# Rebalanced step schedule for the fused attention and MoE block: earlier softmax reciprocals, lagged GELU sum on GpSimd, and the output step split in two

A Trainium2 kernel in raw Bass, reviewed for correctness before it was run.

## The reference

~~~python
import numpy as np
import jax
import jax.numpy as jnp
def _softmax(x, axis=-1):
    return jax.nn.softmax(x, axis=axis)
def _gelu(x):
    return jax.nn.gelu(x, approximate=True)
def _silu(x):
    return jax.nn.silu(x)
def _sigmoid(x):
    return jax.nn.sigmoid(x)
def _layernorm(x, axis=-1, eps=1e-05):
    m = jnp.mean(x, axis=axis, keepdims=True)
    v = jnp.var(x, axis=axis, keepdims=True)
    return (x - m) / jnp.sqrt(v + eps)
def _scatter_add(tgt, idx, src, axis=0):
    return tgt.at[idx].add(src)
def _segment_sum(src, seg, n):
    return jax.ops.segment_sum(src, seg, n)
kernel_name = 'mk_early_fusion_d1_tok_img512_r4_6033d2'
def setup_inputs(seed: int=0):
    np.random.seed(seed)
    _w = jnp.asarray
    def _rec_inputs():
        import jax
        import jax.numpy as jnp
        _rk = jax.random.key(seed)
        x = -0.000147625 + 0.999875 * jax.random.normal(jax.random.fold_in(_rk, 1), (64, 3, 224, 224), jnp.float32)
        txt = 0.00355565 + 0.408319 * jax.random.normal(jax.random.fold_in(_rk, 2), (64, 128, 128), jnp.float32)
        return (x, txt)
    x, txt = _rec_inputs()
    def _L0_tok_setup():
        import jax, jax.numpy as jnp
        import numpy as np
        N_PATCHES = 8
        PATCH = 28
        C = 3
        IN_D = C * PATCH * PATCH
        HID = 128
        SEQ = N_PATCHES * N_PATCHES + 1
        def _positional_embedding(seq_len, dim):
            i = np.arange(seq_len)[:, None].astype(np.float32)
            j = np.arange(dim)[None, :].astype(np.float32)
            ang = i / np.power(100000.0, j / dim)
            pe = np.where(j % 2 == 0, np.sin(ang), np.cos(ang))
            return jnp.asarray(pe, dtype=jnp.float32)
        key = jax.random.key(seed)
        k1, k2, k3, k4 = jax.random.split(key, 4)
        B = 64
        X = jax.random.normal(k1, (B, C, 224, 224), dtype=jnp.float32)
        bound = 1.0 / np.sqrt(IN_D)
        W = jax.random.uniform(k2, (HID, IN_D), minval=-bound, maxval=bound, dtype=jnp.float32)
        b = jax.random.uniform(k3, (HID,), minval=-bound, maxval=bound, dtype=jnp.float32)
        class_token = jax.random.uniform(k4, (1, HID), dtype=jnp.float32)
        pos_embed = _positional_embedding(SEQ, HID)
        return {'X': X, 'W': W, 'b': b, 'class_token': class_token, 'pos_embed': pos_embed}
    _L0_tok_all = _L0_tok_setup()
    _L0_tok_in = {k: v for k, v in _L0_tok_all.items() if k in ('W', 'b', 'class_token', 'pos_embed')}
    del _L0_tok_all
    def _L0_attn_setup():
        import jax, jax.numpy as jnp
        import numpy as np
        NUM_HEADS = 8
        NUM_GROUPS = 32
        EPS = 0.0001
        def group_norm(x, scale, bias):
            b, l, c = x.shape
            xg = x.reshape(b, l, NUM_GROUPS, c // NUM_GROUPS)
            mean = jnp.mean(xg, axis=(1, 3), keepdims=True)
            var = jnp.var(xg, axis=(1, 3), keepdims=True)
            xg = (xg - mean) * jax.lax.rsqrt(var + EPS)
            return xg.reshape(b, l, c) * scale + bias
        key = jax.random.key(seed)
        ks = jax.random.split(key, 6)
        bs, L, C = (4, 256, 128)
        hf = C // NUM_HEADS
        x = jax.random.normal(ks[0], (bs, L, C), dtype=jnp.float32)
        W_qkv = jax.random.normal(ks[1], (C, C * 2), dtype=jnp.float32) * (1.0 / C)
        gn_qkv_scale = jnp.ones((C * 2,), dtype=jnp.float32)
        gn_qkv_bias = jnp.zeros((C * 2,), dtype=jnp.float32)
        rel_emb = jax.random.normal(ks[2], (hf * 2, 2 * L - 1), dtype=jnp.float32) * (1.0 / hf)
        gn_out_scale = jnp.ones((C,), dtype=jnp.float32)
        gn_out_bias = jnp.zeros((C,), dtype=jnp.float32)
        return {'x': x, 'W_qkv': W_qkv, 'gn_qkv_scale': gn_qkv_scale, 'gn_qkv_bias': gn_qkv_bias, 'rel_emb': rel_emb, 'gn_out_scale': gn_out_scale, 'gn_out_bias': gn_out_bias}
    _L0_attn_all = _L0_attn_setup()
    _L0_attn_in = {k: v for k, v in _L0_attn_all.items() if k in ('W_qkv', 'gn_qkv_scale', 'gn_qkv_bias', 'rel_emb', 'gn_out_scale', 'gn_out_bias')}
    del _L0_attn_all
    def _L0_ffn_setup():
        import jax, jax.numpy as jnp
        import numpy as np
        K = 2
        key = jax.random.key(seed)
        ks = jax.random.split(key, 6)
        B, T, d, E, dff = (2, 512, 128, 8, 512)
        x = jax.random.normal(ks[0], (B, T, d), dtype=jnp.float32)
        Wg = jax.random.normal(ks[1], (d, E), dtype=jnp.float32) * 0.02
        W1 = jax.random.normal(ks[2], (E, d, dff), dtype=jnp.float32) * 0.02
        b1 = jnp.zeros((E, dff), dtype=jnp.float32)
        W2 = jax.random.normal(ks[3], (E, dff, d), dtype=jnp.float32) * 0.02
        b2 = jnp.zeros((E, d), dtype=jnp.float32)
        return {'x': x, 'Wg': Wg, 'W1': W1, 'b1': b1, 'W2': W2, 'b2': b2}
    _L0_ffn_all = _L0_ffn_setup()
    _L0_ffn_in = {k: v for k, v in _L0_ffn_all.items() if k in ('Wg', 'W1', 'b1', 'W2', 'b2')}
    del _L0_ffn_all
    return {'x': x, 'txt': txt, 'L0_tok_W': _L0_tok_in['W'], 'L0_tok_b': _L0_tok_in['b'], 'L0_tok_class_token': _L0_tok_in['class_token'], 'L0_tok_pos_embed': _L0_tok_in['pos_embed'], 'L0_attn_W_qkv': _L0_attn_in['W_qkv'], 'L0_attn_gn_qkv_scale': _L0_attn_in['gn_qkv_scale'], 'L0_attn_gn_qkv_bias': _L0_attn_in['gn_qkv_bias'], 'L0_attn_rel_emb': _L0_attn_in['rel_emb'], 'L0_attn_gn_out_scale': _L0_attn_in['gn_out_scale'], 'L0_attn_gn_out_bias': _L0_attn_in['gn_out_bias'], 'L0_ffn_Wg': _L0_ffn_in['Wg'], 'L0_ffn_W1': _L0_ffn_in['W1'], 'L0_ffn_b1': _L0_ffn_in['b1'], 'L0_ffn_W2': _L0_ffn_in['W2'], 'L0_ffn_b2': _L0_ffn_in['b2']}
def reference(x, txt, L0_tok_W, L0_tok_b, L0_tok_class_token, L0_tok_pos_embed, L0_attn_W_qkv, L0_attn_gn_qkv_scale, L0_attn_gn_qkv_bias, L0_attn_rel_emb, L0_attn_gn_out_scale, L0_attn_gn_out_bias, L0_ffn_Wg, L0_ffn_W1, L0_ffn_b1, L0_ffn_W2, L0_ffn_b2):
    import jax
    import jax.numpy as jnp
    def _L0_tok_ref(X, W, b, class_token, pos_embed):
        import jax, jax.numpy as jnp
        import numpy as np
        N_PATCHES = 8
        PATCH = 28
        C = 3
        IN_D = C * PATCH * PATCH
        HID = 128
        SEQ = N_PATCHES * N_PATCHES + 1
        def _positional_embedding(seq_len, dim):
            i = np.arange(seq_len)[:, None].astype(np.float32)
            j = np.arange(dim)[None, :].astype(np.float32)
            ang = i / np.power(100000.0, j / dim)
            pe = np.where(j % 2 == 0, np.sin(ang), np.cos(ang))
            return jnp.asarray(pe, dtype=jnp.float32)
        B = X.shape[0]
        patches = X.reshape(B, C, N_PATCHES, PATCH, N_PATCHES, PATCH)
        patches = patches.transpose(0, 2, 4, 1, 3, 5).reshape(B, N_PATCHES * N_PATCHES, IN_D)
        tokens = jnp.einsum('bpi,hi->bph', patches, W) + b
        cls = jnp.broadcast_to(class_token[None, :, :], (B, 1, HID))
        tokens = jnp.concatenate([cls, tokens], axis=1)
        return tokens * pos_embed[None, :, :]
    def _L0_attn_ref(x, W_qkv, gn_qkv_scale, gn_qkv_bias, rel_emb, gn_out_scale, gn_out_bias):
        import jax, jax.numpy as jnp
        import numpy as np
        NUM_HEADS = 8
        NUM_GROUPS = 32
        EPS = 0.0001
        def group_norm(x, scale, bias):
            b, l, c = x.shape
            xg = x.reshape(b, l, NUM_GROUPS, c // NUM_GROUPS)
            mean = jnp.mean(xg, axis=(1, 3), keepdims=True)
            var = jnp.var(xg, axis=(1, 3), keepdims=True)
            xg = (xg - mean) * jax.lax.rsqrt(var + EPS)
            return xg.reshape(b, l, c) * scale + bias
        bs, L, C = x.shape
        hf = C // NUM_HEADS
        qkv = x @ W_qkv
        qkv = group_norm(qkv, gn_qkv_scale, gn_qkv_bias)
        qkv = qkv.reshape(bs, L, NUM_HEADS, hf * 2).transpose((0, 2, 3, 1))
        q = qkv[:, :, :hf // 2]
        k = qkv[:, :, hf // 2:hf]
        v = qkv[:, :, hf:]
        rel_idx = jnp.arange(L)[:, None] - jnp.arange(L)[None, :] + (L - 1)
        rpe = rel_emb[:, rel_idx]
        rpe_q = rpe[:hf // 2]
        rpe_k = rpe[hf // 2:hf]
        rpe_v = rpe[hf:]
        logits = jnp.einsum('bhdi,bhdj->bhij', q, k) + jnp.einsum('bhdi,dij->bhij', q, rpe_k) + jnp.einsum('bhdi,dij->bhij', k, rpe_q)
        attn = jax.nn.softmax(logits, axis=3).astype(jnp.float32)
        wv = jnp.einsum('bhij,bhdj->bhdi', attn, v)
        wve = jnp.einsum('bhij,dij->bhdi', attn, rpe_v)
        out = (wv + wve).transpose((0, 3, 1, 2)).reshape(bs, L, C)
        return group_norm(out, gn_out_scale, gn_out_bias)
    def _L0_ffn_ref(x, Wg, W1, b1, W2, b2):
        import jax, jax.numpy as jnp
        import numpy as np
        K = 2
        logits = jnp.einsum('btd,de->bte', x, Wg)
        probs = jax.nn.softmax(logits, axis=-1)
        top_p, _top_i = jax.lax.top_k(probs, K)
        top_p = top_p / jnp.sum(top_p, axis=-1, keepdims=True)
        b2_sum = jnp.sum(b2, axis=0)
        out = jnp.zeros_like(x)
        for i in range(K):
            w_in = x * top_p[..., i:i + 1]
            h = jax.nn.gelu(jnp.einsum('btd,edf->ebtf', w_in, W1) + b1[:, None, None, :], approximate=False)
            out = out + jnp.einsum('ebtf,efd->btd', h, W2) + b2_sum
        return out
    h = _L0_tok_ref(x, L0_tok_W, L0_tok_b, L0_tok_class_token, L0_tok_pos_embed)
    h = jnp.concatenate([h, txt], axis=1)
    h = h + _L0_attn_ref(_layernorm(h, axis=-1), L0_attn_W_qkv, L0_attn_gn_qkv_scale, L0_attn_gn_qkv_bias, L0_attn_rel_emb, L0_attn_gn_out_scale, L0_attn_gn_out_bias)
    h = h + _L0_ffn_ref(_layernorm(h, axis=-1), L0_ffn_Wg, L0_ffn_W1, L0_ffn_b1, L0_ffn_W2, L0_ffn_b2)
    return h
_drawn_inputs = setup_inputs
def setup_inputs(seed=0):
    import zlib
    import numpy as np
    out = dict(_drawn_inputs(seed))
    spreads = {'L0_attn_gn_qkv_scale': (1.0, 0.2),
     'L0_attn_gn_qkv_bias': (0.0, 0.1),
     'L0_attn_gn_out_scale': (1.0, 0.2),
     'L0_attn_gn_out_bias': (0.0, 0.1),
     'L0_ffn_b1': (0.0, 0.1),
     'L0_ffn_b2': (0.0, 0.1)}
    factors = {}
    for name, (base, spread) in spreads.items():
        noise = np.random.default_rng([zlib.crc32(name.encode()), seed]).standard_normal(out[name].shape)
        drawn = base * np.exp(spread * noise) if base else spread * noise
        out[name] = jnp.asarray(drawn.astype(out[name].dtype))
    for name, factor in factors.items():
        out[name] = (out[name] * factor).astype(out[name].dtype)
    return out
~~~

## The kernel before

This version passed the check below.

Parts that the change does not touch are left out, as marked.

~~~python
from contextlib import ExitStack
import concourse.bass as bass
from concourse import mybir
F32 = mybir.dt.float32
F32R = mybir.dt.float32r
BF16 = mybir.dt.bfloat16
ACT = mybir.ActivationFunctionType
ALU = mybir.AluOpType
AX = mybir.AxisListType.X
P = 128
B, C_IN, IMG = 64, 3, 224
NP_, PATCH = 8, 28
NPATCH = NP_ * NP_
ROWS = C_IN * PATCH
TXT = 128
L = 1 + NPATCH + TXT
PAIRS = B // 2
T2 = 2 * L
H, HD, DK = 8, 16, 8
BH = 2 * H
OCT = 25
LP = 8 * OCT
GRP = 4
NG = (OCT + GRP - 1) // GRP
JC = [(0, 128), (128, L - 128)]
E, FF = 8, 512
NF = E * FF // P
RING = 4
LAG = 3
GT = [(0, 97), (97, 97), (194, 96), (290, 96)]
GO = [0, 97, L, L + 96]
GW = 97
LN_EPS, GN_EPS = 1e-5, 1e-4
NB0 = 4
NT0 = B // NB0
PARTS0 = 4
CO = {}
_at = 0
for _n, _w in (("ident", P), ("ones", P), ("g8", P), ("g4", P), ("mask_bh", BH), ("mask_r", 8), ("mask_q", 8),
               ("place", 112 + HD + 112)):
    CO[_n] = (_at, _w)
    _at += _w
NCONST = _at
EARLY = "txt mean1 var1 inv1 bc1 proj gmean gvar gaff glo qs0 qs1 sel0 sel1 sel2".split()
OUTPUT = "w2t otr ocopy".split()
SCHEDULE = (
    "c sel3 c sel4 c qs2 sel5 c sel6 c qs3 sel7 c vt0 hkeep max0 c max1 c max2 c mrow c vt1 scores pv0 pv1 rel "
    "place0 txt c place1 mean1 c c omean var1 c ovar c inv1 oaff c bc1 oh2 c proj c mean2 gmean c c var2 gvar c "
    "inv2 gaff c bc2 c glo c gate c gate2 c c top c c bcast w2t xin w2t sel0 w2t qs0 a otr sel1 a ocopy hres qs1 sel2 a"
).split()
AHEAD = SCHEDULE.count("a")
assert SCHEDULE.count("c") + AHEAD == NF and SCHEDULE.count("w2t") == LAG and AHEAD <= LAG
MAX_FILLS = {"max0": range(4), "max1": range(4, 8), "max2": range(8, 13)}
def is_first(t):
    return isinstance(t, int) and t == 0
def resident(nc, ctx):
    sb = lambda n, s: ctx.enter_context(nc.sbuf_tensor(n, s, F32))
    return dict(
        con=sb("con", [P, NCONST]),
        wq_z=sb("wq_z", [P, 192]),
        wk_z=sb("wk_z", [P, 192]),
        wv_s=sb("wv_s", [P, P]),
        vec=sb("vec", [P, 16]),
        pos_s=sb("pos_s", [P, 1 + NPATCH]),
        wg_s=sb("wg_s", [P, E]),
        b1_s=sb("b1_s", [P, NF]),
        b2_s=sb("b2_s", [P, E]),
        rv=sb("rv", [P, (LP + P) * HD]),
        w2_s=sb("w2_s", [P, NF, P]),
        t1=sb("t1", [P, 2 * LP]),
        const_in=ctx.enter_context(nc.semaphore("const_in")))
N_CONST = 16 * (15 + 8)
def patch_embed(nc, a, tok_scratch, R):
    with ExitStack() as ctx:
        sb = lambda n, s, d=F32: ctx.enter_context(nc.sbuf_tensor(n, s, d))
        sem = lambda n: ctx.enter_context(nc.semaphore(n))
# ... lines 77 to 82 left out
        ps = [ctx.enter_context(nc.psum_tensor(f"tok_ps{i}", [P, 512], F32)) for i in range(2)]
        zeroed, w_in, w_hi_ready, w_ready = sem("zeroed"), sem("w_in"), sem("w_hi_ready"), sem("w_ready")
        tok_copied, hi_ready, lo_ready, part_used = (
            sem(n_) for n_ in "tok_copied hi_ready lo_ready part_used".split())
        x_in = [sem(f"x_in{i}") for i in range(2)]
        tok_out = [sem(f"tok_out{i}") for i in range(2)]
        block = ctx.enter_context(nc.Block())
        QS = PATCH // PARTS0
# ... lines 91 to 117 left out
        @block.gpsimd
        def _(pool):
            for x in (wt_hi, wt_lo, xh, xl):
                nc.gpsimd.memset(x[64:P, :, :].bitcast(F32), 0.0).then_inc(zeroed, 1)
            vec = R["vec"]
            for dst, src in [(R["con"][:, :], a["consts"]), (R["wq_z"][:, 64:128], a["wq"]), (R["wk_z"][:, 64:128], a["wk"]),
# ... lines 124 to 126 left out
                             (R["b2_s"][:, :], a["b2"]), (R["w2_s"][:, :, :], a["w2"]), (R["rv"][:, :], a["rel_v"])]:
                pool.dma_start(dst, src).then_inc(R["const_in"], 16)
            for r in range(8):
                c0 = 126 - r
                pool.dma_start(R["t1"][r:P - 7 + r:8, 0:2 * L - 1], a["rel_rev"][:, c0:c0 + 2 * L - 1]).then_inc(R["const_in"], 16)
        @block.tensor
        def _(pe):
# ... lines 134 to 147 left out
        def _(act):
# ... lines 149 to 151 left out
            def copy_tokens(k, slot):
                act.wait_ge(part_used, k * (2 * PARTS0) + (slot + 2) * PARTS0)
                act.wait_ge(tok_out[slot], k * 16 + 16)
                nc.scalar.activation(tok[:, slot, :], ps[slot][:, 0:n], ACT.Copy).then_inc(tok_copied, 1)
            def split(k, slot, before_last):
                act.wait_ge(x_in[slot], (k + 1) * (16 * C_IN * NB0))
                for q in range(PARTS0):
# ... lines 159 to 183 left out
def fused_block(nc, txt, w1, tok_scratch, out, R):
    with ExitStack() as ctx:
        sb = lambda n, s, d=F32: ctx.enter_context(nc.sbuf_tensor(n, s, d))
        sem = lambda n: ctx.enter_context(nc.semaphore(n))
        con, wq_z, wk_z, wv_s, vec, pos_s, wg_s, b1_s, b2_s, rv, w2_s, t1 = (
            R[n] for n in "con wq_z wk_z wv_s vec pos_s wg_s b1_s b2_s rv w2_s t1".split())
        K = {n: con[:, a:a + w] for n, (a, w) in CO.items()}
# ... lines 191 to 231 left out
        bank = [ctx.enter_context(nc.psum_tensor(f"bank{i}", [P, 512], F32)) for i in range(8)]
        zb, yb, lg, pv, misc = bank[0:2], bank[2], bank[3:5], bank[5:7], bank[7]
        LN = {"1": (misc, e1, e2, rs1, rs1_t), "2": (pv[0], t1, t2, rs2, rs2_t)}
# ... lines 235 to 239 left out
        S = {n: sem(n) for n in names}
# ... lines 241 to 244 left out
        GS, GB, OS, OB, BT, CL = vec[:, 0:4], vec[:, 4:8], vec[:, 8:9], vec[:, 9:10], vec[:, 10:11], vec[:, 11:12]
        V2 = lambda t: t[:, 0:T2]
        block = ctx.enter_context(nc.Block())
        def turn(attend, mlp, end, n, late, early):
            f, ahead, w = AHEAD, 0, NF - LAG
            for s in SCHEDULE:
# ... lines 251 to 265 left out
                elif late is not None:
                    attend(s, late)
        def turns(eng, attend, mlp, end, setup=lambda: None):
            for s in EARLY:
                attend(s, 0)
# ... lines 271 to 276 left out
        def ring_wait(eng, sem_, f, n):
            if f >= RING or not is_first(n):
                eng.wait_ge(sem_, n * NF + f - RING + 1)
        @block.sync
        def _(sp):
            def tokens(t):
                sp.dma_start(tok[:, :, :], tok_scratch[:, bass.ds(t * 2, 2), :]).then_inc(S["tok_in"], 16)
                sp.dma_start(txt_s[:, :, :], txt[bass.ds(t * 2, 2), :, :].rearrange("b t c -> t b c")).then_inc(S["tok_in"], 16)
            def store(n):
                sp.wait_ge(S["os_ready"], n * 2 + 4)
# ... lines 287 to 306 left out
        def _(pe):
            mm = nc.tensor.matmul
            def w2_step(f, n):
                if f == 0:
                    pe.wait_ge(S["os_ready"], n * 2 + 2)
                pe.wait_ge(S["hs_done"], n * NF + f + 1)
                mm(yb[:, 0:T2], w2_s[:, f, :], gelu1[:, f % RING, :], start=(f == 0), stop=(f == NF - 1)).then_inc(S["w2_done"], 1)
            def mlp(f, n):
                if f == 0:
                    pe.wait_ge(S["xh_done"], n + 1)
                if f >= 2 or not is_first(n):
                    pe.wait_ge(S["g_done"], n * (2 * NF) + 2 * (f - 2) + 1)
                z = zb[f % 2][:, 0:T2]
                w = slice(f * P, (f + 1) * P)
# ... lines 321 to 325 left out
                if f >= LAG:
                    w2_step(f - LAG, n)
            def end(s, n, f):
                if s == "w2t":
                    w2_step(f, n)
# ... lines 331 to 356 left out
            def attend(s, t):
# ... lines 358 to 384 left out
                elif s == "gmean":
                    pe.wait_ge(S["mv_ready"], t * 4 + 4)
                    mm(lg[1][:, 0:4], g8, mv[:, :, 0], start=True, stop=True).then_inc(S["gmean"], 1)
                elif s == "gvar":
                    pe.wait_ge(S["gspread"], t + 1)
                    mm(lg[1][:, 0:4], g8, gst[:, 3, :], start=True, stop=True).then_inc(S["gvar"], 1)
                elif s[:3] == "sel":
                    part = int(s[3])
# ... lines 393 to 409 left out
                elif s[:3] == "max":
                    if s == "max0":
                        pe.wait_ge(S["q_spread"], t * 4 + 2)
                    for i in MAX_FILLS[s]:
# ... lines 414 to 419 left out
                        m.then_inc(S["max_ready"], 1)
                elif s == "mrow":
                    pe.wait_ge(S["max_done"], t * 13 + 13)
                    pe.wait_ge(S["v_copied"], t * 4 + 2)
                    nc.tensor.transpose(misc[0:OCT, 0:P], mx[:, 0:OCT], ident).then_inc(S["mx_t"], 1)
                elif s == "vt1":
                    pe.wait_ge(S["mt_ready"], t + 1)
                    transpose_v(1, t)
                elif s == "scores":
                    pe.wait_ge(S["q_spread"], t * 4 + 4)
                    i = 0
                    for g in range(NG):
                        octs = range(g * GRP, min(OCT, (g + 1) * GRP))
                        for c, (j0, jn) in enumerate(JC):
                            pe.wait_ge(S["max_done"], t * 13 + 12 + i) if i < 2 else pe.wait_ge(S["exp_done"], t * 14 + i - 1)
                            ps = lg[(1 + i) % 2]
# ... lines 436 to 441 left out
                            for o in octs:
# ... lines 443 to 447 left out
                                m = mm(part, pick_o[0:32 + OCT, o:o + 1].broadcast_to([32 + OCT, jn]), mt[0:32 + OCT, :],
                                       start=False, stop=(o == octs[-1]))
                            m.then_inc(S["scores"], 1)
                            i += 1
                elif s in ("pv0", "pv1"):
                    b = int(s[2])
                    pe.wait_ge(S["exp_done"], t * 14 + 14)
                    pe.wait_ge(S["v_copied"], t * 4 + 2 + 2 * b)
                    for hh in range(H):
                        for c, (j0, jn) in enumerate(JC):
                            m = mm(pv[b][:, hh // 4 * 256:hh // 4 * 256 + LP], v_pad[0:jn, c, hh, :],
                                   pr[c][0:jn, :, H * b + hh, :], start=(hh == 0 and c == 0), stop=False,
                                   skip_group_check=True)
                    m.then_inc(S["pv_done"], 1)
                elif s == "rel":
                    for g in range(NG):
                        octs = range(g * GRP, min(OCT, (g + 1) * GRP))
                        if g >= 2:
                            pe.wait_ge(S["wm_done"], t * NG + g - 1)
                        ps = lg[(1 + g) % 2]
                        for o in octs:
                            part = ps[:, (o - octs[0]) * P:(o - octs[0] + 1) * P]
                            mm(part, rv[:, (8 * o + P) * HD:(8 * o + P) * HD + P], pr[0][:, o, :, :], start=True, stop=False)
                            m = mm(part, rv[0:JC[1][1], 8 * o * HD:8 * o * HD + P], pr[1][0:JC[1][1], o, :, :],
                                   start=False, stop=True)
                        m.then_inc(S["rel_ready"], 1)
                elif s in ("place0", "place1"):
                    b = int(s[5])
                    pe.wait_ge(S["wm_done"], t * NG + NG)
                    for hh in range(H):
                        m = mm(pv[b][:, hh // 4 * 256:hh // 4 * 256 + LP], K["place"][:, 112 - 16 * hh:112 - 16 * hh + P],
                               pr[0][:, :, H * b + hh, :], start=False, stop=(hh == H - 1), skip_group_check=True)
                    m.then_inc(S["pv_ready"], 1)
                elif s == "omean":
                    pe.wait_ge(S["omv"], t * 2 + 2)
                    mm(pv[0][:, 0:2], g4, mv_o[:, :, 0], start=True, stop=True).then_inc(S["omean"], 1)
                elif s == "ovar":
                    pe.wait_ge(S["ospread"], t + 1)
                    mm(pv[0][:, 0:2], g4, gst_o[:, 3, 0:2], start=True, stop=True).then_inc(S["ovar"], 1)
                elif s == "gate":
                    pe.wait_ge(S["x2"], t + 1)
                    for k, a in enumerate(GO):
                        m = mm(pv[0][0:GW, 8 * k:8 * k + 8], t2[:, a:a + GW], wg_s[:, :], start=True, stop=True)
                    m.then_inc(S["logits"], 1)
                elif s == "top":
                    pe.wait_ge(S["p1_ready"], t + 1)
                    nc.tensor.transpose(pv[0][0:8, 0:GW], ep[0:GW, :], ident[0:GW, 0:GW]).then_inc(S["ep_tr"], 1)
                elif s == "bcast":
                    pe.wait_ge(S["ep_copied"], t + 1)
                    broadcast(pv[0], 8, 0, ep_t[:, :])
                    broadcast(pv[1], 8, 4, ep_t[:, :]).then_inc(S["bcast_ready"], 1)
            pe.wait_ge(S["const_in"], N_CONST)
            pe.wait_ge(S["setup_dve"], 15)
            turns(pe, attend, mlp, end, lambda: pe.wait_ge(S["w1_split"], 4))
        @block.vector
        def _(dve):
            v = nc.vector
            def carry_wait(k):
                v.memset(wait_slot[:, k:k + 1], 0.0)
            def mlp(f, n):
                dve.wait_ge(S["z_ready"], n * NF + f + 1)
                ring_wait(dve, S["hs_done"], f, n)
                v.tensor_tensor(gelu2[:, f % RING, :], zb[f % 2][:, 0:T2], ratio[:, :], ALU.mult).then_inc(S["z2_done"], 1)
            def end(s, n, _f):
                if s == "otr":
                    dve.wait_ge(S["w2_done"], n * NF + NF)
                    dve.wait_ge(S["hres_done"], n + 1)
                    v.tensor_tensor(hres[:, :], yb[:, 0:T2], hres[:, :], ALU.add).then_inc(S["ot_ready"], 1)
                elif s == "ocopy":
                    dve.wait_ge(S["o_t"], n + 1)
                    dve.wait_ge(S["out_done"], n * 64 + 64)
                    v.tensor_copy(o_s[0:GW, 0:2, :], yb[0:GW, 0:2 * P].rearrange("p (k c) -> p k c", k=2)).then_inc(S["os_ready"], 1)
                    v.tensor_copy(o_s[0:96, 2:4, :], yb[0:96, 2 * P:4 * P].rearrange("p (k c) -> p k c", k=2)).then_inc(S["os_ready"], 1)
            def layernorm(s, k, t):
                src = h[:, :, :].rearrange("p b l -> p (b l)") if k == "1" else h2[:, :]
                ps, delta, sq, rs, rs_t = LN[k]
                if s == "mean":
                    dve.wait_ge(S["mean" + k], t + 1)
                    v.tensor_tensor(V2(delta), src, ps[:, 0:T2], ALU.subtract).then_inc(S["delta" + k], 1)
                    dve.wait_ge(S["delta" + k], t + 1)
                    v.tensor_tensor(V2(sq), V2(delta), V2(delta), ALU.mult).then_inc(S["square" + k], 1)
                elif s == "var":
                    dve.wait_ge(S["var" + k], t + 1)
                    v.tensor_scalar(rs[0:GW, 0:4], ps[0:GW, 0:4], LN_EPS, None, ALU.add).then_inc(S["vareps" + k], 1)
                elif s == "inv":
                    dve.wait_ge(S["rstd_tr" + k], t + 1)
# ... lines 534 to 536 left out
                    v.tensor_tensor(V2(sq), V2(delta), ps[:, 0:T2], ALU.mult).then_inc(S["x" + k], 1)
            def group_spread(m, stats, gs, psum, ready, tmp, done, t):
                gm, dm, d2, spread = (gs[:, i, 0:m] for i in range(4))
                dve.wait_ge(ready, t + 1)
                v.tensor_copy(gm, psum)
                v.tensor_tensor(dm, stats[:, 0:m, 0], psum, ALU.subtract).then_inc(tmp, 1)
                dve.wait_ge(tmp, t * 2 + 1)
                v.tensor_tensor(d2, dm, dm, ALU.mult).then_inc(tmp, 1)
                dve.wait_ge(tmp, t * 2 + 2)
                v.tensor_tensor(spread, d2, stats[:, 0:m, 1], ALU.add).then_inc(done, 1)
            def group_affine(m, gs, rstd, part, done, scale, bias, t):
                gm, _, d2, _, rs, sc, bi = (gs[:, i, 0:m] for i in range(7))
                dve.wait_ge(rstd, t + 1)
                v.tensor_tensor(sc, scale, rs, ALU.mult).then_inc(part, 1)
                dve.wait_ge(part, t * 2 + 1)
                v.tensor_tensor(d2, gm, sc, ALU.mult).then_inc(part, 1)
                dve.wait_ge(part, t * 2 + 2)
                v.tensor_tensor(bi, bias, d2, ALU.subtract).then_inc(done, 1)
            def attend(s, t):
                if s == "txt":
                    dve.wait_ge(S["tok_in"], t * 32 + 32)
                    if not is_first(t):
                        dve.wait_ge(S["h_kept"], t)
                    v.scalar_tensor_tensor(out=h[:, :, 1:1 + NPATCH], in0=tok[:, :, :], scalar=BT,
                                           in1=pos_s[:, 1:].unsqueeze(1).broadcast_to([P, 2, NPATCH]),
                                           op0=ALU.add, op1=ALU.mult).then_inc(S["h_ready"], 1)
                    dve.wait_ge(S["txt_t"], t + 1)
                    v.tensor_copy(h[:, :, 1 + NPATCH:], misc[:, 0:2 * P].rearrange("p (b l) -> p b l", b=2)).then_inc(S["h_ready"], 1)
                elif s in ("mean1", "mean2"):
                    layernorm("mean", s[4], t)
                elif s in ("var1", "var2"):
                    layernorm("var", s[3], t)
                elif s in ("inv1", "inv2"):
                    layernorm("inv", s[3], t)
                elif s in ("bc1", "bc2"):
                    layernorm("bc", s[2], t)
                elif s == "proj":
                    dve.wait_ge(S["qk_ready"], t + 1)
                    v.bn_stats(st[:, 0, :], misc[:, 0:L]).then_inc(S["bn"], 1)
# ... lines 576 to 581 left out
                    for k in range(4):
                        v.bn_aggr(mv[:, k, :], st[:, k, :]).then_inc(S["mv_ready"], 1)
                elif s == "gmean":
                    group_spread(4, mv, gst, lg[1][:, 0:4], S["gmean"], S["gtmp"], S["gspread"], t)
                elif s == "gvar":
                    dve.wait_ge(S["gvar"], t + 1)
                    v.tensor_scalar(gst[:, 4, :], lg[1][:, 0:4], GN_EPS, None, ALU.add).then_inc(S["gve"], 1)
                elif s == "gaff":
                    group_affine(4, gst, S["grstd"], S["affine_part"], S["affine"], GS, GB, t)
                elif s == "glo":
                    dve.wait_ge(S["norm"], t * 6 + 4)
                    for x, lo, hi in ((e1[:, 0:L], q_lo, q_hi), (e1[:, LP:LP + L], k_lo, k_hi)):
# ... lines 594 to 597 left out
                        bh = 2 * (i % 8)
                        dve.wait_ge(S["sel_ready"], t * 16 + i + 1)
                        v.tensor_tensor(a_bd[i // 8][:, :, bh:bh + 2, :].rearrange("p o b r -> p b o r"),
                                        lg[i % 2][:, :].rearrange("p (b x) -> p b x", b=2)[:, :, 0:LP].rearrange("p b (o r) -> p b o r", r=8),
                                        K["mask_q"].unsqueeze(1).unsqueeze(1).broadcast_to([P, 2, OCT, 8]),
                                        ALU.mult).then_inc(S["sel_done"], 1)
                elif s[:3] == "max":
                    for i in MAX_FILLS[s]:
                        dve.wait_ge(S["max_ready"], t * 13 + i + 1)
                        w = 2 if 2 * i + 1 < OCT else 1
                        v.tensor_reduce(mx[:, 2 * i:2 * i + w], lg[i % 2][:, :].rearrange("p (k x) -> p k x", k=2)[:, 0:w, 0:L],
                                        AX, ALU.max).then_inc(S["max_done"], 1)
                elif s == "mrow":
                    dve.wait_ge(S["mx_t"], t + 1)
                    v.tensor_scalar(mt[0:OCT, :], misc[0:OCT, 0:P], -1.0, None, ALU.mult).then_inc(S["mt_hi"], 1)
                    dve.wait_ge(S["mt_hi"], t + 1)
                    v.scalar_tensor_tensor(out=mt[32:32 + OCT, :], in0=misc[0:OCT, 0:P], scalar=-1.0, in1=mt[0:OCT, :],
                                           op0=ALU.mult, op1=ALU.subtract).then_inc(S["mt_ready"], 1)
                elif s == "rel":
                    for g in range(NG):
                        w = min(OCT, (g + 1) * GRP) - g * GRP
                        dve.wait_ge(S["rel_ready"], t * NG + g + 1)
                        v.tensor_tensor(pr[0][:, g * GRP:g * GRP + w, :, :].rearrange("p o b r -> p (o b) r"),
                                        lg[(1 + g) % 2][:, 0:w * P].rearrange("p (x r) -> p x r", r=8),
                                        K["mask_r"].unsqueeze(1).broadcast_to([P, w * BH, 8]), ALU.mult).then_inc(S["wm_done"], 1)
                elif s in ("place0", "place1"):
                    b = int(s[5])
                    bs = slice(b * L, (b + 1) * L)
                    dve.wait_ge(S["pv_ready"], t * 2 + b + 1)
                    halves = ((0, 0, 64), (256, 64, 0))
                    for a, n_, d_ in halves:
                        v.reciprocal(t2[n_:n_ + 64, bs], pv[b][d_:d_ + 64, a:a + L]).then_inc(S["rec_done"], 1)
                    for k, (a, n_, _) in enumerate(halves):
                        dve.wait_ge(S["rec_done"], t * 4 + 2 * b + k + 1)
                        v.tensor_tensor(t1[n_:n_ + 64, bs], pv[b][n_:n_ + 64, a:a + L], t2[n_:n_ + 64, bs],
                                        ALU.mult).then_inc(S["o_part"], 1)
                    dve.wait_ge(S["o_part"], t * 4 + 2 * b + 2)
                    v.bn_stats(st_o[:, b, :], t1[:, bs]).then_inc(S["obn"], 1)
                    dve.wait_ge(S["obn"], t * 2 + b + 1)
                    carry_wait(1 + b)
                    v.bn_aggr(mv_o[:, b, :], st_o[:, b, :]).then_inc(S["omv"], 1)
                elif s == "omean":
                    group_spread(2, mv_o, gst_o, pv[0][:, 0:2], S["omean"], S["otmp"], S["ospread"], t)
                elif s == "ovar":
                    dve.wait_ge(S["ovar"], t + 1)
                    v.tensor_scalar(gst_o[:, 4, 0:2], pv[0][:, 0:2], GN_EPS, None, ALU.add).then_inc(S["ove"], 1)
                elif s == "oaff":
                    group_affine(2, gst_o, S["orstd"], S["oaff_part"], S["oaffine"],
                                 OS.broadcast_to([P, 2]), OB.broadcast_to([P, 2]), t)
                elif s == "oh2":
                    for b in range(2):
                        dve.wait_ge(S["onorm"], t * 2 + b + 1)
                        bs = slice(b * L, (b + 1) * L)
                        v.tensor_tensor(h2[:, bs], h2[:, bs], t2[:, bs], ALU.add).then_inc(S["h2_ready"], 1)
                elif s == "gate":
                    dve.wait_ge(S["logits"], t + 1)
                    carry_wait(3)
                    for k in range(4):
                        v.max(top8[0:GW, k, :], pv[0][0:GW, 8 * k:8 * k + 8]).then_inc(S["top_done"], 1)
                    dve.wait_ge(S["top_done"], t * 4 + 4)
                    v.tensor_tensor(dl[0:GW, 0:4], top8[0:GW, :, 1], top8[0:GW, :, 0], ALU.subtract).then_inc(S["dl_ready"], 1)
                elif s == "gate2":
                    dve.wait_ge(S["e_ready"], t + 1)
                    v.tensor_scalar(dl[0:GW, 4:8], ep[0:GW, 0:4], 1.0, None, ALU.add).then_inc(S["e1_ready"], 1)
                    dve.wait_ge(S["e1_ready"], t + 1)
                    v.reciprocal(ep[0:GW, 4:8], dl[0:GW, 4:8]).then_inc(S["p1_ready"], 1)
                elif s == "top":
                    dve.wait_ge(S["ep_tr"], t + 1)
                    v.tensor_copy(ep_t[:, 0:GW], pv[0][0:8, 0:GW]).then_inc(S["ep_copied"], 1)
                elif s == "bcast":
                    dve.wait_ge(S["bcast_ready"], t + 1)
                    v.tensor_tensor(V2(t1), V2(t2), pv[1][:, 0:T2], ALU.mult).then_inc(S["xp_done"], 1)
                elif s == "xin":
                    if not is_first(t):
                        dve.wait_ge(S["z2_done"], t * NF)
                    v.tensor_copy(ratio[:, :], pv[0][:, 0:T2]).then_inc(S["ffn_in"], 1)
                    dve.wait_ge(S["xh_done"], t + 1)
                    v.tensor_tensor(x_lo[:, :], V2(t1), x_hi[:, :].bitcast(F32), ALU.subtract).then_inc(S["ffn_in"], 1)
                elif s == "hres":
                    if not is_first(t):
                        dve.wait_ge(S["o_t"], t)
                    v.tensor_scalar(hres[:, :], h2[:, :], b2x2[:, :], None, ALU.add).then_inc(S["hres_done"], 1)
            z = S["setup_dve"]
            v.memset(wq_z[:, 0:64], 0.0); v.memset(wq_z[:, 128:192], 0.0)
# ... lines 682 to 704 left out
            dve.wait_ge(z, 11)
            v.tensor_scalar(b2x2[:, :], b2x2[:, :], 2.0, None, ALU.mult).then_inc(z, 1)
            v.tensor_copy(rw_hi[:, :], V2(t1)).then_inc(z, 1)
            dve.wait_ge(z, 13)
# ... lines 709 to 711 left out
            def split_w1():
                for piece in range(2):
# ... lines 714 to 717 left out
                    v.tensor_tensor(w1_lo[:, a], w1_st, w1_hi[:, a].bitcast(F32), ALU.subtract).then_inc(S["w1_split"], 1)
            turns(dve, attend, mlp, end, split_w1)
        @block.scalar
        def _(act):
            a = nc.scalar.activation
            def mlp(f, n):
                act.wait_ge(S["z2_done"], n * NF + f + 1)
                ring_wait(act, S["w2_done"], f, n)
                a(gelu1[:, f % RING, :], zb[f % 2][:, 0:T2], ACT.Gelu, bias=b1_s[:, f:f + 1]).then_inc(S["g_done"], 1)
                a(gelu2[:, f % RING, :], gelu2[:, f % RING, :], ACT.Gelu, bias=b1_s[:, f:f + 1]).then_inc(S["g_done"], 1)
            def copy_v(b, t):
                act.wait_ge(S["vt"], t * 2 + b + 1)
                if b == 1:
                    act.wait_ge(S["pv_done"], t * 2 + 1)
                for c, (j0, jn) in enumerate(JC):
                    blk = v_pad[0:jn, c, :, :].rearrange("p h n -> p (h n)")
                    dst = bass.AP(tensor=blk.tensor, offset=blk.offset, ap=[list(blk.ap[0]), [P + HD, H], [1, HD]])
                    a(dst, misc[0:jn, c * P:(c + 1) * P].rearrange("p (h d) -> p h d", h=H), ACT.Copy).then_inc(S["v_copied"], 1)
            def attend(s, t):
                if s == "gaff":
                    act.wait_ge(S["affine"], t + 1)
                    sc, bi = gst[:, 5, :], gst[:, 6, :]
# ... lines 740 to 743 left out
                    for b in range(2):
                        a(e2[:, b * L:(b + 1) * L], lg[0][:, b * L:(b + 1) * L], ACT.Identity,
                          bias=bi[:, 2 + b:3 + b], scale=sc[:, 2 + b:3 + b]).then_inc(S["norm"], 1)
                elif s == "vt0":
                    copy_v(0, t)
                elif s == "hkeep":
                    if not is_first(t):
                        act.wait_ge(S["hres_done"], t)
                    a(h2[:, :], h[:, :, :].rearrange("p b l -> p (b l)"), ACT.Copy).then_inc(S["h_kept"], 1)
                elif s == "scores":
                    i = 0
                    for g in range(NG):
                        w = min(OCT, (g + 1) * GRP) - g * GRP
                        for c, (j0, jn) in enumerate(JC):
                            act.wait_ge(S["scores"], t * 14 + i + 1)
                            a(pr[c][0:jn, g * GRP:g * GRP + w, :, :].rearrange("p o b r -> p (o b r)"),
                              lg[(1 + i) % 2][0:jn, 0:w * P], ACT.Exp).then_inc(S["exp_done"], 1)
                            i += 1
                elif s == "pv0":
                    copy_v(1, t)
                elif s == "oaff":
                    act.wait_ge(S["oaffine"], t + 1)
                    for b in range(2):
                        bs = slice(b * L, (b + 1) * L)
                        a(t2[:, bs], t1[:, bs], ACT.Identity, bias=gst_o[:, 6, b:b + 1], scale=gst_o[:, 5, b:b + 1]).then_inc(S["onorm"], 1)
                elif s == "xin":
                    act.wait_ge(S["xp_done"], t + 1)
                    a(x_hi[:, :], V2(t1), ACT.Copy).then_inc(S["xh_done"], 1)
            act.wait_ge(S["setup_dve"], 9)
            act.wait_ge(S["const_in"], N_CONST)
            turns(act, attend, mlp, lambda s, n, f: None)
        @block.gpsimd
        def _(pool):
            g = nc.gpsimd
            def mlp(f, n):
                pool.wait_ge(S["g_done"], n * (2 * NF) + 2 * f + 2)
                g.tensor_tensor(gelu1[:, f % RING, :], gelu1[:, f % RING, :], gelu2[:, f % RING, :], ALU.add).then_inc(S["hs_done"], 1)
            def rsqrt(x, ready, done, t):
                pool.wait_ge(ready, t + 1)
                g.tensor_tensor(x, x, half[0:x.shape[0], 0:1].broadcast_to(list(x.shape)), ALU.pow).then_inc(done, 1)
            def attend(s, t):
                if s in ("var1", "var2"):
                    rsqrt(LN[s[3]][3][0:GW, 0:4], S["vareps" + s[3]], S["rstd" + s[3]], t)
                elif s == "gvar":
                    rsqrt(gst[:, 4, :], S["gve"], S["grstd"], t)
                elif s == "ovar":
                    rsqrt(gst_o[:, 4, 0:2], S["ove"], S["orstd"], t)
                elif s[:2] == "qs":
                    k, part = divmod(int(s[2]), 2)
                    x = (q_hi, q_lo)[k]
                    if k == 0:
                        pool.wait_ge(S["norm"], t * 6 + 4)
                    else:
                        pool.wait_ge(S["lo"], t * 2 + 2)
                    o0, on = ((0, 13), (13, OCT - 13))[part]
                    g.tensor_tensor(q_bd[k][:, o0:o0 + on, :, :],
                                    x[:, 8 * o0:8 * (o0 + on)].bitcast(F32).rearrange("p (o r) -> p o r", r=8).unsqueeze(2).broadcast_to([P, on, BH, 8]),
                                    K["mask_bh"].unsqueeze(1).unsqueeze(3).broadcast_to([P, on, BH, 8]), ALU.mult).then_inc(S["q_spread"], 1)
                elif s == "gate":
                    pool.wait_ge(S["dl_ready"], t + 1)
                    g.tensor_tensor(ep[0:GW, 0:4], half[0:GW, 1:2].broadcast_to([GW, 4]), dl[0:GW, 0:4], ALU.pow).then_inc(S["e_ready"], 1)
            pool.wait_ge(S["setup_dve"], 9)
            pool.wait_ge(S["const_in"], N_CONST)
            turns(pool, attend, mlp, lambda s, n, f: None)
def build(nc, a, out):
    tok_scratch = nc.dram_tensor("tok_scratch", (P, B, NPATCH), F32, kind="Internal").ap()
    with ExitStack() as ctx:
        R = resident(nc, ctx)
        patch_embed(nc, a, tok_scratch, R)
        fused_block(nc, a["txt"], a["w1"], tok_scratch, out.rearrange("b l c -> (b l) c"), R)
def shape_constants(np):
    c = np.zeros((P, NCONST), np.float32)
    p = np.arange(P)
    def put(name, value):
        a, w = CO[name]
        c[:, a:a + w] = value
    put("ident", np.eye(P))
    put("ones", 1.0 / P)
    put("g8", (p[:, None] // 8 == p[None] // 8) / 8.0)
    put("g4", (p[:, None] // 4 == p[None] // 4) / 4.0)
    put("mask_bh", p[:, None] // DK == np.arange(BH)[None])
    put("mask_r", p[:, None] // HD == np.arange(8)[None])
    put("mask_q", p[:, None] % 8 == np.arange(8)[None])
    w = np.zeros((P, 112 + HD + 112))
    w[:, 112:112 + HD] = p[:, None] % HD == np.arange(HD)[None]
    put("place", w)
    return c
def kernel(**inputs):
# ... lines 832 to 837 left out
    def gn_columns(v):
        q, k, val = (v.reshape(H, 2 * HD)[:, s].reshape(-1) for s in parts)
        return [np.concatenate([q, q]), np.concatenate([k, k]), val, val]
    rel = i["L0_attn_rel_emb"]
    arrays = {
        "x": i["x"], "txt": i["txt"],
        "w_tok": i["L0_tok_W"].reshape(P, ROWS, PATCH).transpose(1, 2, 0),
        "b_tok": i["L0_tok_b"].reshape(P, 1), "cls": i["L0_tok_class_token"].reshape(P, 1),
        "pos": i["L0_tok_pos_embed"].T,
        "wq": qkv[:, :, parts[0]].reshape(P, -1), "wk": qkv[:, :, parts[1]].reshape(P, -1), "wv": qkv[:, :, parts[2]].reshape(P, -1),
        "gn_in": np.stack(gn_columns(i["L0_attn_gn_qkv_scale"]) + gn_columns(i["L0_attn_gn_qkv_bias"]), 1),
        "rel_rev": rel[0:HD, ::-1], "rel_v": rel[HD:2 * HD].T[np.maximum(np.arange(LP + P)[None] - np.arange(P)[:, None] + 64, 0)].reshape(P, -1),
        "gn_out": np.stack([i["L0_attn_gn_out_scale"], i["L0_attn_gn_out_bias"]], 1),
        "wg": i["L0_ffn_Wg"], "w1": i["L0_ffn_W1"], "b1": i["L0_ffn_b1"].reshape(NF, P).T,
        "w2": i["L0_ffn_W2"].reshape(NF, P, P).transpose(1, 0, 2), "b2": i["L0_ffn_b2"].T,
        "consts": shape_constants(np),
    }
    arrays = {f"in_{k}": np.ascontiguousarray(v) for k, v in arrays.items()}
    nc = bacc.Bacc("TRN2", target_bir_lowering=False, num_devices=1)
    aps = {k[3:]: nc.dram_tensor(k, v.shape, mybir.dt.from_np(v.dtype), kind="ExternalInput").ap() for k, v in arrays.items()}
    out = nc.dram_tensor("out", (B, L, P), F32, kind="ExternalOutput").ap()
# ... lines 859 to 861 left out
~~~

## The change

The change shortens cross-engine stalls in the software-pipelined turn. The softmax denominators are inverted on VectorE as soon as the `pv` matmuls finish, in a new `rec0` step and inside `rel`, so the `place` steps only multiply. GpSimd adds the two GELU halves `SUM_LAG = 2` chunks behind, and its last two sums move into the `w2t` steps. The residual add becomes its own step `ot`, ahead of the PE transposes in `otr`, and several LayerNorm and GroupNorm steps shift to leave more MLP chunks between dependent stages.

~~~diff
--- before.py
+++ after.py
@@ -26,8 +26,9 @@
 E, FF = 8, 512
 NF = E * FF // P
 RING = 4
 LAG = 3
+SUM_LAG = 2
 GT = [(0, 97), (97, 97), (194, 96), (290, 96)]
 GO = [0, 97, L, L + 96]
 GW = 97
 LN_EPS, GN_EPS = 1e-5, 1e-4
@@ -41,13 +42,13 @@
     CO[_n] = (_at, _w)
     _at += _w
 NCONST = _at
 EARLY = "txt mean1 var1 inv1 bc1 proj gmean gvar gaff glo qs0 qs1 sel0 sel1 sel2".split()
-OUTPUT = "w2t otr ocopy".split()
+OUTPUT = "w2t ot otr ocopy".split()
 SCHEDULE = (
-    "c sel3 c sel4 c qs2 sel5 c sel6 c qs3 sel7 c vt0 hkeep max0 c max1 c max2 c mrow c vt1 scores pv0 pv1 rel "
-    "place0 txt c place1 mean1 c c omean var1 c ovar c inv1 oaff c bc1 oh2 c proj c mean2 gmean c c var2 gvar c "
-    "inv2 gaff c bc2 c glo c gate c gate2 c c top c c bcast w2t xin w2t sel0 w2t qs0 a otr sel1 a ocopy hres qs1 sel2 a"
+    "c sel3 c sel4 c qs2 sel5 c sel6 c qs3 sel7 c vt0 hkeep max0 c max1 c max2 c mrow c vt1 scores pv0 rec0 pv1 rel "
+    "place0 txt place1 c c omean mean1 c c ovar var1 c inv1 oaff c bc1 oh2 c proj c mean2 c gmean c var2 gvar c c "
+    "inv2 gaff c bc2 c glo c gate c gate2 c top c c bcast w2t xin w2t sel0 w2t ot a sel1 qs0 otr a ocopy hres sel2 qs1 a"
 ).split()
 AHEAD = SCHEDULE.count("a")
 assert SCHEDULE.count("c") + AHEAD == NF and SCHEDULE.count("w2t") == LAG and AHEAD <= LAG
 MAX_FILLS = {"max0": range(4), "max1": range(4, 8), "max2": range(8, 13)}
@@ -473,8 +474,9 @@
                         m.then_inc(S["rel_ready"], 1)
                 elif s in ("place0", "place1"):
                     b = int(s[5])
                     pe.wait_ge(S["wm_done"], t * NG + NG)
+                    pe.wait_ge(S["rec_done"], t * 4 + 2 * b + 2)
                     for hh in range(H):
                         m = mm(pv[b][:, hh // 4 * 256:hh // 4 * 256 + LP], K["place"][:, 112 - 16 * hh:112 - 16 * hh + P],
                                pr[0][:, :, H * b + hh, :], start=False, stop=(hh == H - 1), skip_group_check=True)
                     m.then_inc(S["pv_ready"], 1)
@@ -508,9 +510,9 @@
                 dve.wait_ge(S["z_ready"], n * NF + f + 1)
                 ring_wait(dve, S["hs_done"], f, n)
                 v.tensor_tensor(gelu2[:, f % RING, :], zb[f % 2][:, 0:T2], ratio[:, :], ALU.mult).then_inc(S["z2_done"], 1)
             def end(s, n, _f):
-                if s == "otr":
+                if s == "ot":
                     dve.wait_ge(S["w2_done"], n * NF + NF)
                     dve.wait_ge(S["hres_done"], n + 1)
                     v.tensor_tensor(hres[:, :], yb[:, 0:T2], hres[:, :], ALU.add).then_inc(S["ot_ready"], 1)
                 elif s == "ocopy":
@@ -551,8 +553,13 @@
                 dve.wait_ge(part, t * 2 + 1)
                 v.tensor_tensor(d2, gm, sc, ALU.mult).then_inc(part, 1)
                 dve.wait_ge(part, t * 2 + 2)
                 v.tensor_tensor(bi, bias, d2, ALU.subtract).then_inc(done, 1)
+            HALVES = ((0, 0, 64), (256, 64, 0))
+            def reciprocals(b, t):
+                dve.wait_ge(S["pv_done"], t * 2 + b + 1)
+                for a, n_, d_ in HALVES:
+                    v.reciprocal(t2[n_:n_ + 64, b * L:(b + 1) * L], pv[b][d_:d_ + 64, a:a + L]).then_inc(S["rec_done"], 1)
             def attend(s, t):
                 if s == "txt":
                     dve.wait_ge(S["tok_in"], t * 32 + 32)
                     if not is_first(t):
@@ -612,23 +619,24 @@
                     v.tensor_scalar(mt[0:OCT, :], misc[0:OCT, 0:P], -1.0, None, ALU.mult).then_inc(S["mt_hi"], 1)
                     dve.wait_ge(S["mt_hi"], t + 1)
                     v.scalar_tensor_tensor(out=mt[32:32 + OCT, :], in0=misc[0:OCT, 0:P], scalar=-1.0, in1=mt[0:OCT, :],
                                            op0=ALU.mult, op1=ALU.subtract).then_inc(S["mt_ready"], 1)
+                elif s == "rec0":
+                    reciprocals(0, t)
                 elif s == "rel":
                     for g in range(NG):
                         w = min(OCT, (g + 1) * GRP) - g * GRP
+                        if g == 2:
+                            reciprocals(1, t)
                         dve.wait_ge(S["rel_ready"], t * NG + g + 1)
                         v.tensor_tensor(pr[0][:, g * GRP:g * GRP + w, :, :].rearrange("p o b r -> p (o b) r"),
                                         lg[(1 + g) % 2][:, 0:w * P].rearrange("p (x r) -> p x r", r=8),
                                         K["mask_r"].unsqueeze(1).broadcast_to([P, w * BH, 8]), ALU.mult).then_inc(S["wm_done"], 1)
                 elif s in ("place0", "place1"):
                     b = int(s[5])
                     bs = slice(b * L, (b + 1) * L)
                     dve.wait_ge(S["pv_ready"], t * 2 + b + 1)
-                    halves = ((0, 0, 64), (256, 64, 0))
-                    for a, n_, d_ in halves:
-                        v.reciprocal(t2[n_:n_ + 64, bs], pv[b][d_:d_ + 64, a:a + L]).then_inc(S["rec_done"], 1)
-                    for k, (a, n_, _) in enumerate(halves):
+                    for k, (a, n_, _) in enumerate(HALVES):
                         dve.wait_ge(S["rec_done"], t * 4 + 2 * b + k + 1)
                         v.tensor_tensor(t1[n_:n_ + 64, bs], pv[b][n_:n_ + 64, a:a + L], t2[n_:n_ + 64, bs],
                                         ALU.mult).then_inc(S["o_part"], 1)
                     dve.wait_ge(S["o_part"], t * 4 + 2 * b + 2)
@@ -774,11 +782,17 @@
             turns(act, attend, mlp, lambda s, n, f: None)
         @block.gpsimd
         def _(pool):
             g = nc.gpsimd
-            def mlp(f, n):
+            def gelu_sum(f, n):
                 pool.wait_ge(S["g_done"], n * (2 * NF) + 2 * f + 2)
                 g.tensor_tensor(gelu1[:, f % RING, :], gelu1[:, f % RING, :], gelu2[:, f % RING, :], ALU.add).then_inc(S["hs_done"], 1)
+            def mlp(f, n):
+                if f >= SUM_LAG:
+                    gelu_sum(f - SUM_LAG, n)
+            def end(s, n, f):
+                if s == "w2t" and f >= NF - SUM_LAG:
+                    gelu_sum(f, n)
             def rsqrt(x, ready, done, t):
                 pool.wait_ge(ready, t + 1)
                 g.tensor_tensor(x, x, half[0:x.shape[0], 0:1].broadcast_to(list(x.shape)), ALU.pow).then_inc(done, 1)
             def attend(s, t):
@@ -803,9 +817,9 @@
                     pool.wait_ge(S["dl_ready"], t + 1)
                     g.tensor_tensor(ep[0:GW, 0:4], half[0:GW, 1:2].broadcast_to([GW, 4]), dl[0:GW, 0:4], ALU.pow).then_inc(S["e_ready"], 1)
             pool.wait_ge(S["setup_dve"], 9)
             pool.wait_ge(S["const_in"], N_CONST)
-            turns(pool, attend, mlp, lambda s, n, f: None)
+            turns(pool, attend, mlp, end)
 def build(nc, a, out):
     tok_scratch = nc.dram_tensor("tok_scratch", (P, B, NPATCH), F32, kind="Internal").ap()
     with ExitStack() as ctx:
         R = resident(nc, ctx)
~~~

## The check

The check is the build for the chip, then a run in the instruction-level simulator with its race detector on. The run must end, and the outputs must be finite and agree with the reference within bounds. The ways it can end:

A. it passes
B. a data race: two accesses to the same memory (SBUF, PSUM or DRAM) that nothing orders, a PSUM bank conflict among them
C. a semaphore race: a wait that different increments can meet, or an increment or clear that is not ordered with a wait and can change what the wait sees
D. deadlock or hang: instructions wait on each other for ever, whether the build finds the cycle, the simulator stops, or the run times out
E. NaN or inf turns up in an output or on the way
F. wrong values: finite, but they differ from the reference by more than the check allows
G. a read of memory that was never written or still holds another tile's data, or an access out of bounds
H. the build refuses the kernel: no space, an operand or instruction that the hardware rules do not allow, or a check of the builder such as low-precision accumulation
I. the chip stops the program with an error

## The review, before the run

**Reciprocals before `place` (highest risk).** They now read `pv[b]` between two halves of one accumulation.
- Values: for `a=0` the denominators sit on partitions 64–127, and for `a=256` on 0–63. `K["place"][:, 112-16*hh:...]` has nonzero columns only at 16hh..16hh+15. Heads 0–3 therefore touch partitions 0–63 of the first half, and heads 4–7 touch 64–127 of the second. Denominators only ever gain zeros, so inverting earlier gives the same number.
- Order in: `dve.wait_ge(S["pv_done"], t * 2 + b + 1)` matches one increment per `pv` step.
- Order out: the PE's new `pe.wait_ge(S["rec_done"], t * 4 + 2 * b + 2)` covers both increments of that `b`. VectorE issues b=0 in `rec0` and b=1 at `g == 2` of `rel`, so the values run 4t+1..4t+4 in the order awaited. No PE write meets the VectorE read in the same bank.
- Meanwhile the PE writes `pv[1]` or the `lg` banks, and ScalarE reads `misc`. These are other banks.
- The read falls before any `stop=True`. The Trainium skill's PSUM page allows a synchronised read of a partial sum inside a group, and these matmuls carry `skip_group_check=True`. A simulator check on open groups is the remaining doubt.

**`t2` is written earlier.** Its previous users are `gate` (PE, closed by `logits`) and `bcast` (VectorE, closed by `xp_done` → `xh_done`), both in the turn before. Between `rec0` and `place1` only the b=1 reciprocals in `rel` write `t2`, in the columns of b=1. `oaff` overwrites it only after `oaffine`, which follows `o_part`. The same-engine read is guarded by `rec_done`.

**GELU sum lag.** NF = 32.
- `mlp` does sums 0..29 (f = 2..31). `end` does 30 and 31, because `w` starts at `NF - LAG` = 29 and `f >= NF - SUM_LAG` skips 29. That gives 32 `hs_done` increments per pair, in order.
- PE chunk f needs sum f−3, which GpSimd does at chunk f−1. `w2t` 29 needs the sum made at chunk 31, and `w2t` 30 and 31 need sums made in the same step.
- VectorE's ring wait at f needs sum f−4, made at chunk f−2. ScalarE needs `w2_done` for f−4, issued by the PE at chunk f−1.
- Across pairs, the `a` chunks 0, 1, 2 need sums 28, 29, 30, all issued before the first `a`. `gelu1` and `gelu2` slots are never overwritten before their readers finish.

**Schedule counts.** `c` = 10 + 12 + 7 = 29 and `a` = 3, total 32. `w2t` = 3, so the assert holds. `ot` is in `OUTPUT`. `rec0` matches no prefix test in the visible branches (`sel`, `max`, `qs`).

**`ot` and `otr`.** VectorE waits on `w2_done` n·32+32 and `hres_done`, then raises `ot_ready`. The transposes come later on the PE, and `ocopy` and `hres` still wait on `o_t`. The `a` chunk and `sel1` in between do not use `yb`; the next use is `w2_step(0)` behind `os_ready`.

**Moved norms.** The users of `misc` (vt0, mrow, vt1, pv0, txt, mean1, var1, inv1, bc1, proj, gaff) keep their relative order, as do those of `pv[0]` (place, omean, ovar, mean2...). `omean` waits for `omv` 2t+2, so both `place` reads are over. Swapping `omean`/`mean1` and `ovar`/`var1` touches disjoint banks and buffers.

**Deadlock.** Every visible wait points to an earlier step, or to an acyclic handoff inside the same step. This includes `place1` on `rec_done` 4t+4, which VectorE raises in `rel` after `pv1`. GpSimd's `qs0` and `qs1` wait only on `norm`, and q_bd's former readers precede `proj` on the PE.

**Shapes, space, dtypes.** There are no new tensors or semaphores. The reciprocal slices are unchanged and fully written by `pv`.

**Least trust:** the mid-accumulation read of `pv[b]`, then the left-out dispatch lines in `turn`. The old `end` calls on PE and VectorE already needed the same gating.

A 0.82, B 0.05, C 0.02, D 0.04, E 0.01, F 0.02, G 0.02, H 0.02, I 0.00

Forecast: A.

## The result

The version passed the check.

## Which parts matter

Each of these was run through the same check:

- the change without its part at lines 45 to 477 (from `OUTPUT = "w2t otr ocopy".split()`) of the kernel before: read memory that it had not written, or went out of bounds ("RuntimeError: Attempt to read data for sbuf tensor t2 (id: 36) accessed memory that's potentially conflicting with /   - xt (line 76, ")
- the change without its part at lines 619 to 630 (from `dve.wait_ge(S["rel_ready"], t * NG + g + 1)`) of the kernel before: failed with a data race ("RaceCondition: Single-core race (core 0) / READ(t2) without proper synchronization with prior op WRITE(t2) which is DVE instruction #167, but this READ is only synchronized with DVE instructions through #166. / Prior Instruction I-3559 : DVE Reciprocal wait:S[pv_ready]>=1 out=[dt.float32@t2_set:[[400, 64], [1, 193]]] in=[dt.float32@bank5_set+32768:[[512, 64], [1, 193]]]  update:S[rec_done]++1")

## Why

The riskiest change moves the softmax reciprocals ahead of `place`, and both part-removed runs concern it.

**One count, two halves.** `rec_done` is a bare counter shared by both halves of a pair. Each pair must raise it exactly four times, in the order awaited. `rec0` gives 4t+1 and 4t+2. The call under `if g == 2:` in `rel` gives 4t+3 and 4t+4. The multiply waits with `dve.wait_ge(S["rec_done"], t * 4 + 2 * b + k + 1)`, so each value means one particular reciprocal.

**Too few increments.** The first run put back the old `OUTPUT` and schedule and dropped the PE wait, so no `rec0` step (and no `ot` step) was left. On the first pair, `reciprocals(1, t)` alone raised the counter to 2. That satisfied the waits for 1 and 2 in `place0`, although the b=0 part of `t2` had not been computed. The tool then refused a read of `t2` whose memory conflicts with `xt`.

**Too many increments.** The second run kept `rec0`, dropped the call in `rel` and put the old reciprocals back in the `place` steps, which makes six increments per pair. The first-pair wait for 1 had already been met by `rec0`, so it did not cover the repeated write. The tool names that write: a reciprocal carrying `wait:S[pv_ready]>=1`, reading `bank5`, which is `pv[0]`. Its input starts at 32768 = 64·512, so it is the `(0, 0, 64)` half. The full change has each reciprocal once and passes.

**PSUM order and values.** The read of `pv[b]` is ordered after its matmuls by `dve.wait_ge(S["pv_done"], t * 2 + b + 1)`. The next writer, `place`, waits with `pe.wait_ge(S["rec_done"], t * 4 + 2 * b + 2)`. While that read can run, the PE uses bank 6 (for b=0) or the `lg` banks.

The early value is final because `place` adds nonzero terms only at partitions 16hh to 16hh+15 of half `hh // 4`. The denominators sit in the opposite 64 partitions and gain only zeros. The numerators still change, so the multiply had to stay behind `pv_ready`, and it does.

**GELU sums.** At chunk f GpSimd makes sum f−2. PE chunk f needs sum f−3, made at chunk f−1. VectorE chunk f needs sum f−4, made at chunk f−2. `mlp` makes sums 0 to 29. `end` makes 30 and 31 at the `w2t` steps, which start at `NF - LAG` = 29. Thirty-two increments per pair keep `n * NF + f + 1` true.

Leaving the old empty callback in `turns(pool, attend, mlp, end)` would give only 30, and the `w2t` step for 30 would wait for 31 for ever (not run).

**Output split.** VectorE now makes the residual sum in `ot`. `SCHEDULE` and `OUTPUT` both name it; the code that uses `OUTPUT` is in lines left out. No visible instruction between `ot` and `otr` writes `yb`, which next restarts behind `os_ready`.

**Not settled.** No run removes the PE's `rec_done` wait alone. It may be implied by `wm_done` at 7t+7, whose later increments come from VectorE instructions issued after the reciprocals. The lagged sums, the `ot` split and the moved norm steps were not removed one at a time either. How `turn` calls `end`, and the PE's `otr` code, are in lines left out, so there the pass is the evidence.

## On a chip

The pass does not exercise real PSUM timing for the VectorE read of `pv[b]` between two matmul runs of one accumulation; the Trainium skill's "PSUM — Partial Sum Buffer" page says hardware allows such a read when it is synchronised, and the `pv_done` and `rec_done` waits supply that. Whether the new order is faster rests on nothing shown.

## The review in hindsight

The forecast was right. The deciding step was counting `rec_done`: "the values run 4t+1..4t+4 in the order awaited". Both part-removed runs break exactly that property, one with an increment pair missing and one with a pair repeated. The zero-contribution argument for the denominators closed the numerical question.

The line "The same-engine read is guarded by `rec_done`" is right for this code; it rests on each reciprocal being issued once and in order, which the review's count showed, and the two runs show what a missing or repeated pair does. Its named least-trusted place, the mid-accumulation read, caused no complaint in the passing run. The GELU counts and the schedule totals (10 + 12 + 7 chunks plus 3 ahead) check out against the code.

## What to carry to other kernels

When a producer moves to an earlier step, move every part together: the step name in the schedule, the new call, the removal of the old call, and the waits. A counting semaphore shared by several producers does not by itself say which of them raised it, so recount it for one full trip: a missing producer let a wait pass on another's increments into a bad read, and a repeated one became a race. Before reading PSUM in the middle of an accumulation for a value that must be final, show that later matmuls add only zeros there, and check the waits in both directions against every engine that uses that bank.
